# A change to a kernel

A Trainium2 kernel in raw Bass. Each change is traced through the code before it is run; then its result is given, and at the end why.

## The inputs

From the reference program:

~~~python
kernel_name = 'mk_seq_postln_d1_jaxref_r8_22b81a'
_drawn_inputs = setup_inputs
def setup_inputs(seed: int=0):
    np.random.seed(seed)
    _w = jnp.asarray
    def _L0_attn_setup():
        import jax, jax.numpy as jnp
        import numpy as np
        DIM = 512
        N_HEADS = 32
        N_KV_HEADS = 8
        HEAD_DIM = DIM // N_HEADS
        N_REP = N_HEADS // N_KV_HEADS
        ROPE_BASE = 500000.0
        B, S = (2, 256)
        def _rope_cos_sin(seq_len, head_dim):
            inv_freq = 1.0 / ROPE_BASE ** (jnp.arange(0, head_dim, 2, dtype=jnp.float32) / head_dim)
            t = jnp.arange(seq_len, dtype=jnp.float32)
            freqs = jnp.outer(t, inv_freq)
            return (jnp.cos(freqs), jnp.sin(freqs))
        def _apply_rope(x, cos, sin):
            half = x.shape[-1] // 2
            x1, x2 = (x[..., :half], x[..., half:])
            return jnp.concatenate([x1 * cos - x2 * sin, x2 * cos + x1 * sin], axis=-1)
        key = jax.random.key(seed)
        k1, k2, k3 = jax.random.split(key, 3)
        x = jax.random.normal(k1, (B, S, DIM), dtype=jnp.float32)
        qkv_out = (N_HEADS + 2 * N_KV_HEADS) * HEAD_DIM
        w_qkv = jax.random.normal(k2, (qkv_out, DIM), dtype=jnp.float32) * DIM ** (-0.5)
        w_o = jax.random.normal(k3, (DIM, DIM), dtype=jnp.float32) * DIM ** (-0.5)
        return {'x': x, 'w_qkv': w_qkv, 'w_o': w_o}
    _L0_attn_in = _L0_attn_setup()
    def _L0_ffn_setup():
        import jax, jax.numpy as jnp
        import numpy as np
        B, S, D, O, E, R = (4, 256, 512, 512, 8, 16)
        SCALING = 32.0 / 16.0
        MAX_THRESHOLD = 0.125
        key = jax.random.key(seed)
        ks = jax.random.split(key, 8)
        return {'x': jax.random.normal(ks[0], (B, S, D), jnp.float32), 'W_base': jax.random.normal(ks[1], (O, D), jnp.float32) * (1.0 / np.sqrt(D)), 'b_base': jax.random.normal(ks[2], (O,), jnp.float32) * 0.02, 'W_gate': jax.random.normal(ks[3], (E, D), jnp.float32) * (1.0 / np.sqrt(D)), 'W_thr': jax.random.normal(ks[4], (D,), jnp.float32) * (1.0 / np.sqrt(D)), 'b_thr': jax.random.normal(ks[5], (1,), jnp.float32) * 0.02, 'A_w': jax.random.normal(ks[6], (E, R, D), jnp.float32) * (1.0 / np.sqrt(D)), 'B_w': jax.random.normal(ks[7], (E, O, R), jnp.float32) * (1.0 / np.sqrt(R))}
    _L0_ffn_in = _L0_ffn_setup()
    _d = {'L0_attn_x': _L0_attn_in['x'], 'L0_attn_w_qkv': _L0_attn_in['w_qkv'], 'L0_attn_w_o': _L0_attn_in['w_o'], 'L0_ffn_W_base': _L0_ffn_in['W_base'], 'L0_ffn_b_base': _L0_ffn_in['b_base'], 'L0_ffn_W_gate': _L0_ffn_in['W_gate'], 'L0_ffn_W_thr': _L0_ffn_in['W_thr'], 'L0_ffn_b_thr': _L0_ffn_in['b_thr'], 'L0_ffn_A_w': _L0_ffn_in['A_w'], 'L0_ffn_B_w': _L0_ffn_in['B_w']}
    _x0 = _d['L0_attn_x']
    _d['L0_attn_x'] = jax.random.normal(jax.random.fold_in(jax.random.key(seed), 1), (4, 256, 512), dtype=_x0.dtype)
    del _x0
    return _d
def setup_inputs(seed=0):
    import zlib
    import numpy as np
    out = dict(_drawn_inputs(seed))
    spreads = {}
    factors = {'L0_ffn_b_base': 5.53}
    for name, (base, spread) in spreads.items():
        noise = np.random.default_rng([zlib.crc32(name.encode()), seed]).standard_normal(out[name].shape)
        drawn = base * np.exp(spread * noise) if base else spread * noise
        out[name] = jnp.asarray(drawn.astype(out[name].dtype))
    for name, factor in factors.items():
        out[name] = (out[name] * factor).astype(out[name].dtype)
    return out
~~~

## The kernel

This version passes the check below. Parts that the changes do not touch are left out, as marked.

~~~python
from contextlib import ExitStack
import math
import concourse.bass as bass
from concourse import mybir
F32 = mybir.dt.float32
F32R = mybir.dt.float32r
BF16 = mybir.dt.bfloat16
F16 = mybir.dt.float16
ALU = mybir.AluOpType
ACT = mybir.ActivationFunctionType
AX = mybir.AxisListType
P = 128
B, S, D = 4, 256, 512
NT = S // P
KC = D // P
G, R, DH = 8, 4, 16
H = G * R
QK = (R + 1) * P
QKV = QK + G * DH
E, LR = 8, 16
AG = E * LR + E + 2
EPS = 1e-5
SCALING = 2.0
MAX_THRESHOLD = 0.125
SCALE = 1.0 / math.sqrt(DH)
Q_PARTS = (0, 1, 0, 1, 2, 0)
K_PARTS = (0, 0, 1, 1, 0, 2)
ROWS = 16 * len(Q_PARTS)
PAIRS = G // 2
QUAD = 2 * DH
UNITS = B * G
PCOLS = R * S + R * P
MASKED = -1e37
WARM_UP = 56
WAIT_WARM = 130
PROBS = 3
KEEP = 24
GROUP = 2
GROUPS = G // GROUP
V_RING = 3
LAG_ST, LAG_PV = 4, 5
STEPS = UNITS + LAG_PV
PLAN = {
# ... lines 44 to 55 left out
SPLIT_STEP = {(1, 0): 2, (1, 1): 3, (1, 2): 5, (2, 0): 8, (2, 1): 9, (2, 2): 11, (3, 0): 14, (3, 1): 15, (3, 2): 19}
FILL_STEP = {1: 5, 2: 11, 3: 20}
CHUNK_STEP = (1, 2, 4, 5, 6, 7, 8, 10, 11, 12)
KINDS = {"q": "qkv", "w": "wo", "y": "yT", "a": "adapt", "f": "ffn", "h": "hT"}
X_TOK_STEP = (11, 20, 28, 33)
def build(nc, xT, x, wqkv, wo, wb, ag, bw, bbase, bthr, tab, out):
    ctx = ExitStack()
    with ctx:
        def sb(name, shape, dt):
            return ctx.enter_context(nc.sbuf_tensor(name, shape, dt))
        def sem(name):
            return ctx.enter_context(nc.semaphore(name))
        raw = sb("raw", [P, 3 * QKV], F32)
        s_buf, y_buf = (raw[:, i * NT * D:(i + 1) * NT * D].rearrange("p (t d) -> p t d", t=NT) for i in range(2))
        h_w = raw[:, 2 * NT * D:2 * NT * D + NT * E * LR].rearrange("p (t n) -> p t n", t=NT)
# ... lines 71 to 98 left out
        mean_var = sb("mean_var", [P, NT, 2], F32)
        var_eps = sb("var_eps", [P, NT], F32)
        rstd = sb("rstd", [P, NT], F32)
# ... lines 102 to 112 left out
        late_hT = [spare_hi[:, 2 * KC * S + i * S:2 * KC * S + (i + 1) * S].rearrange("p (t q) -> p t q", t=NT)
                   for i in range(2)]
        ident = sb("ident", [P, P], F32)
# ... lines 116 to 120 left out
        half = sb("half", [P, NT], F32)
        score = [ctx.enter_context(nc.psum_tensor(f"score{i}", [P, 512], F32)) for i in range(2)]
        st = [ctx.enter_context(nc.psum_tensor(f"st{i}", [P, 512], F32)) for i in range(2)]
        o_ps = ctx.enter_context(nc.psum_tensor("o_ps", [P, 512], F32))
        accs = [ctx.enter_context(nc.psum_tensor(f"acc{i}", [P, 512], F32)) for i in range(2)]
        turn_ps = ctx.enter_context(nc.psum_tensor("turn", [P, 512], F32))
        raw_in = [sem(f"raw_in{i}") for i in range(3)]
        raw_hi = sem("raw_hi")
        raw_lo = sem("raw_lo")
        first_in = [sem(f"first_in{i}") for i in range(4)]
        xT_in, x_in, small_in, tab_in = sem("xT_in"), sem("x_in"), sem("small_in"), sem("tab_in")
        xT_hi_done, xT_lo_done = sem("xT_hi_done"), sem("xT_lo_done")
        consts, ones = sem("consts"), sem("ones")
        acc_full, acc_free, h_copied = sem("acc_full"), sem("acc_free"), sem("h_copied")
        turn_full, turn_free = sem("turn_full"), sem("turn_free")
        swap_done, rope_done, rest_done = sem("swap_done"), sem("rope_done"), sem("rest_done")
        v_step = sem("v_step")
        part_done = [sem(f"part_done{i}") for i in range(3)]
        aug_in = [sem(f"aug_in{i}") for i in range(2)]
        max_in = [sem(f"max_in{i}") for i in range(2)]
        score_full, score_free = sem("score_full"), sem("score_free")
        st_full, exp_done, masked = sem("st_full"), sem("exp_done"), sem("masked")
        pv_done, o_read, attn_done, attn_hi, attn_lo = sem("pv_done"), sem("o_read"), sem("attn_done"), sem("attn_hi"), sem("attn_lo")
        turn_hi = sem("turn_hi")
        stat_done, rstd_done, ln_done, yb_done = sem("stat_done"), sem("rstd_done"), sem("ln_done"), sem("yb_done")
        gate_act, gate_dve, hw_done = sem("gate_act"), sem("gate_dve"), sem("hw_done")
        dve_chain, pool_chain = sem("dve_chain"), sem("pool_chain")
        stored = [sem(f"stored{i}") for i in range(NT)]
        def s_of(b):
            return late_s if b % 2 else s_buf
        def y_of(b):
            return late_y if b % 2 else y_buf
        def yT_of(b):
            return late_yT if b % 2 else (yT_hi, yT_lo)
        def hT_of(b):
            return late_hT if b % 2 else (hT_hi, hT_lo)
        LN, EVAC = ("wo", "ffn"), ("qkv", "wo", "ffn")
        ACC, TURN = ("qkv", "wo", "adapt", "ffn"), ("max", "yT", "hT")
        def pieces(j, late):
            found = []
            for word in PLAN.get(j, "|").split("|")[late].split():
                name, _, q = word.partition(".")
                found.append(((KINDS[name[0]], int(name[1]), int(name[2])), int(q) if q else None))
            return found
        def turns(j, late):
            now = [task for task, q in pieces(j, late) if q is None]
            if not late and j % GROUP == 0 and 0 < j <= UNITS:
                now.insert(0, ("max", (j - 1) // G, (j // GROUP - 1) % GROUPS))
            return now
        def dense_of(j):
            return [task for late in (False, True) for task, q in pieces(j, late) if q == 3]
# ... lines 172 to 174 left out
        def nth(task, kinds):
            return sum(t[0] in kinds for t in order[:order.index(task)])
# ... lines 177 to 184 left out
        def bank(task):
            return banks[task]
        def last_user(task):
            users = [t for t in begun if banks[t] is banks[task]]
            i = users.index(task)
            return users[i - 1] if i else None
# ... lines 191 to 199 left out
        def held(n):
            if n < first_chunks:
                place = (raw[:, 0:2 * S], raw[:, 2 * S:4 * S], raw[:, 4 * S:8 * S], x_tok[:, :, :].rearrange("p t d -> p (t d)"))[n]
                return place.rearrange("p (k n) -> p k n", n=S)
            return raw[:, slot(n) * QKV:slot(n) * QKV + chunks[n][1]]
        def slot(n):
            return (n - first_chunks) % 3
        def landed(n):
            return first_in[n] if n < first_chunks else raw_in[slot(n)]
        def arrived(n):
            return 16 if n < first_chunks else 16 * ((n - first_chunks) // 3 + 1)
        def turned_pair(n):
            if n == 0 or n > 2:
                return swapped[:, :], roped_cos[:, :]
            return prob[:, n - 1, 0:2 * S], prob[:, n - 1, 2 * S:4 * S]
        chunk_step = {n: CHUNK_STEP[n - first_chunks] for n in range(first_chunks, len(chunks))}
        first_step = {b: min(j for j in PLAN if f"q{b}0.0" in PLAN[j]) for b in (2, 3)}
        def copies(b):
            return 2 * len(Q_PARTS) * (b // 2 + 1) + (Q_PARTS.count(0) if b % 2 == 0 else 0)
        block = ctx.enter_context(nc.Block())
        @block.sync
        def _(sp):
            def load_chunk(n):
                if n >= first_chunks:
                    sp.wait_ge(raw_lo, max(n - 2, first_chunks))
                sp.dma_start(held(n), chunks[n][0]).then_inc(landed(n), 16)
            def load_xT(b):
                if b:
                    sp.wait_ge(xT_lo_done, b)
                sp.dma_start(xT_raw[:, :, :], xT[b]).then_inc(xT_in, 16)
            def fill_aug(b, kinds):
                i = b % 2
                if b >= 2:
                    sp.wait_ge(st_full, 3 * G * (b - 1))
                for n in kinds:
                    sp.wait_ge(part_done[n], 3 * (b + 1))
                    for s in range(len(Q_PARTS)):
                        if Q_PARTS[s] == n:
# ... lines 238 to 242 left out
            def fill_first(tasks, kinds):
                heads = slice(2 * tasks[0], 2 * tasks[-1] + 2)
                for n in kinds:
                    sp.wait_ge(part_done[n], tasks[-1] + 1)
                    for s in range(len(Q_PARTS)):
                        if Q_PARTS[s] == n:
                            q = q_aug[0][s:ROWS:len(Q_PARTS), :, :].rearrange("p (g r) t -> p g r t", r=R)
                            sp.dma_start(q[:, :, heads, :], part[n][:, heads, :]).then_inc(aug_in[0], 16)
            def fill_max(b, k):
                n = GROUPS * b + k
                sp.wait_ge(turn_free, nth(("max", b, k), TURN) + 1)
                for c in range(2):
                    sp.dma_start(q_aug[b % 2][ROWS + c:ROWS + c + 1, GROUP * R * k:GROUP * R * (k + 1), :],
                                 m_part[c][:, :]).then_inc(max_in[n % 2], 16)
            load_xT(0)
            for n in range(first_chunks):
                load_chunk(n)
            sp.dma_start(tables[:, :, :], tab).then_inc(tab_in, 16)
            load_xT(1)
            sp.dma_start(b_row[:, :], bbase).then_inc(small_in, 16)
            sp.dma_start(b_thr[:, :], bthr).then_inc(small_in, 16)
            fill_first((0,), (0,))
            fill_first((1,), (0,))
            fill_first((0, 1), (1,))
            sp.wait_ge(part_done[0], 3)
            for s in range(len(K_PARTS)):
                if K_PARTS[s] == 0:
                    sp.dma_start(k_aug[0][s:ROWS:len(K_PARTS), :, :], part[0][:, R, :]).then_inc(aug_in[0], 16)
            fill_first((0, 1), (2,))
            def store(b, t):
                sp.wait_ge(ln_done, nth(("ffn", b, t), LN) + 1)
                sp.dma_start(out[b][:, t, :], s_of(b)[:, t, :]).then_inc(stored[t], 16)
            for j in range(STEPS):
                for n in chunk_step:
                    if chunk_step[n] == j + 1:
                        load_chunk(n)
                for b in range(B):
                    if b > 1 and j == max(first_step[b] - 4, 0):
                        load_xT(b)
                    if j == X_TOK_STEP[b]:
                        if b:
                            sp.wait_ge(acc_free, nth(("wo", b - 1, 1), EVAC) + 1)
                        sp.dma_start(x_tok[:, :, :], x[b]).then_inc(x_in, 16)
                for kind, b, t in turns(j, False):
                    if kind == "max":
                        fill_max(b, t)
                for b in range(1, B):
                    if j == FILL_STEP[b]:
                        fill_aug(b, (0,))
                    if j == FILL_STEP[b] + 1:
                        fill_aug(b, (1, 2))
                for kind, b, t in dense_of(j - 2):
                    if kind == "ffn":
                        store(b, t)
            for kind, b, t in dense_of(STEPS - 1) + dense_of(STEPS):
                if kind == "ffn":
                    store(b, t)
            for t in range(NT):
                sp.wait_ge(stored[t], 16 * B)
        @block.tensor
        def _(pe):
            def take(task, kinds, full, free):
                n = nth(task, kinds)
                if n:
                    pe.wait_ge(free, n)
            def three(dst, a_hi, a_lo, b_hi, b_lo, first, last):
                pe.matmul(dst, a_hi, b_hi, start=first, stop=False)
                pe.matmul(dst, a_hi, b_lo, start=False, stop=False)
                return pe.matmul(dst, a_lo, b_hi, start=False, stop=last)
            def bank_free(task):
                owner = last_user(task)
                if owner is None:
                    if task in tail:
                        pe.wait_ge(score_free, 3 * UNITS)
                elif owner[0] == "adapt":
                    pe.wait_ge(h_copied, owner[1] + 1)
                else:
                    pe.wait_ge(acc_free, nth(owner, EVAC) + 1)
            def dense_quarter(task, q):
                kind, b, t = task
# ... lines 323 to 346 left out
                elif kind == "adapt":
                    tt = q // 2
                    pe.wait_ge(turn_free, nth(("yT", b, tt), TURN) + 1)
                    for k in (2 * (q % 2), 2 * (q % 2) + 1):
                        if b == 0 and q == 0:
# ... lines 352 to 354 left out
                else:
# ... lines 356 to 363 left out
                    else:
                        if q == 0:
                            pe.wait_ge(turn_free, nth(("yT", b, t), TURN) + 1)
                        last = three(acc[:, :], yT_of(b)[0][:, t, q, :], yT_of(b)[1][:, t, q, :], wb_hi[:, q, :], wb_lo[:, q, :],
                                     q == 0, False)
                    if kind == "ffn" and q == KC - 1 and b < B - 1:
                        pe.wait_ge(turn_free, nth(("hT", b, t), TURN) + 1)
                        last = three(acc[:, :], hT_of(b)[0][:, t, :], hT_of(b)[1][:, t, :], bw_hi[:, :], bw_lo[:, :], False, True)
                if q == 3 and not (kind == "ffn" and b == B - 1):
                    last.then_inc(acc_full, 1)
            def adapters(t):
                pe.wait_ge(turn_free, nth(("hT", B - 1, t), TURN) + 1)
                three(bank(("ffn", B - 1, t))[:, :], late_hT[0][:, t, :], late_hT[1][:, t, :], bw_hi[:, :], bw_lo[:, :],
                      False, True).then_inc(acc_full, 1)
# ... lines 378 to 428 left out
                        last = pe.matmul(o_ps[QUAD * r:QUAD * (r + 1), odd * S + kb * P:(odd + 1) * S],
                                         v_one[:, b % V_RING, kb, g, :], (late if kb else early)[:, r, :],
                                         start=(not odd and kb == 0), stop=True, skip_group_check=True)
                last.then_inc(pv_done, 1)
            def max_turn(b, k):
                take(("max", b, k), TURN, turn_full, turn_free)
                pe.wait_ge(score_free, 3 * GROUP * (GROUPS * b + k + 1))
                pe.transpose(turn_ps[0:NT * GROUP * R, 0:P], neg_max[:, (GROUPS * b + k) % 2, :, :].rearrange("p h t -> p (h t)"),
                             ident[:, :]).then_inc(turn_full, 1)
            def turn_rows(task, src, ready, count):
                take(task, TURN, turn_full, turn_free)
                pe.wait_ge(ready, count)
                for k in range(KC):
                    last = pe.transpose(turn_ps[:, k * P:(k + 1) * P], src[:, k * P:(k + 1) * P], ident[:, :])
                last.then_inc(turn_full, 1)
            def turn(task):
                kind, b, t = task
                if kind == "max":
                    max_turn(b, t)
                if kind == "yT":
                    turn_rows(task, y_of(b)[:, t, :], ln_done, nth(("wo", b, t), LN) + 1)
                if kind == "hT":
                    take(task, TURN, turn_full, turn_free)
                    pe.wait_ge(hw_done, b + 1)
                    pe.transpose(turn_ps[:, 0:P], h_w[:, t, :], ident[:, :]).then_inc(turn_full, 1)
            def keep_warm(task):
                bank_free(task)
                for _ in range(KEEP):
                    pe.matmul(bank(task)[:, 0:P], ident_b[:, :], ident_b[:, :], start=True, stop=True)
            def dense(j, late):
                for task, q in pieces(j, late):
                    if q is None:
                        turn(task)
                    else:
                        dense_quarter(task, q)
            pe.wait_ge(consts, 2)
            for _ in range(WARM_UP):
                pe.matmul(score[0][:, 0:P], ident_b[:, :], ident_b[:, :], start=True, stop=True)
            for i in range(3):
                for q in range(4):
                    dense_quarter(("qkv", 0, i), q)
            for _ in range(WAIT_WARM):
                pe.matmul(score[1][:, 0:P], ident_b[:, :], ident_b[:, :], start=True, stop=True)
            for j in range(STEPS):
                first, second, third = j < UNITS, 0 <= j - LAG_ST < UNITS, 0 <= j - LAG_PV < UNITS
                if second:
                    scores_t(j - LAG_ST, 0)
# ... lines 476 to 496 left out
        def _(act):
            def high(n):
                act.wait_ge(landed(n), arrived(n))
                _, _, hi, _, scale = chunks[n]
                act.activation(hi, held(n), ACT.Copy, scale=scale).then_inc(raw_hi, 1)
            def x_high(b):
                act.wait_ge(xT_in, 16 * (b + 1))
                if b:
                    act.wait_ge(acc_full, nth(("qkv", b - 1, 2), ACC) + 1)
                act.activation(xT_hi[:, :, :], xT_raw[:, :, :], ACT.Copy).then_inc(xT_hi_done, 1)
            def qkv(b, i):
                acc = bank(("qkv", b, i))
# ... lines 509 to 513 left out
                swapped = turned_pair(n)[0]
                act.activation(swapped[0:64, 0:w], acc[64:128, 0:w], ACT.Copy).then_inc(swap_done, 1)
                act.activation(swapped[64:128, 0:w], acc[0:64, 0:w], ACT.Copy).then_inc(swap_done, 1)
                if i == 2:
                    if b >= V_RING:
# ... lines 519 to 521 left out
                    act.activation(v_one[:, b % V_RING, :, :, 0:DH].rearrange("p t g d -> p (t g) d"),
                                   acc[:, S:2 * S].rearrange("p (n d) -> p n d", d=DH), ACT.Copy).then_inc(v_step, 1)
            def exps(u, n):
                i = u % PROBS
                if u >= PROBS and n == 0:
                    act.wait_ge(pv_done, u - PROBS + 1)
                use = 3 * u + n
                act.wait_ge(st_full, use + 1)
                act.activation(prob[:, i, n * 512:(n + 1) * 512], st[use % 2][:, :], ACT.Exp, scale=SCALE).then_inc(exp_done, 1)
            def attn_high(n):
                b, pair = divmod(n, PAIRS)
                act.wait_ge(attn_done, n + 1)
                if b >= 2 and pair == 0:
                    act.wait_ge(acc_full, nth(("wo", b - 2, NT - 1), ACC) + 1)
                act.activation(aT_hi[:, b % 2, pair, :], attn[:, n % 2, :], ACT.Copy).then_inc(attn_hi, 1)
            def turned(task):
                kind, b, t = task
                act.wait_ge(turn_full, nth(task, TURN) + 1)
                if b >= 2:
                    act.wait_ge(acc_full, nth(("ffn", b - 2, t), ACC) + 1)
                act.activation(yT_of(b)[0][:, t, :, :].rearrange("p k q -> p (k q)"), turn_ps[:, :], ACT.Copy).then_inc(turn_hi, 1)
            def h_turned(task):
                kind, b, t = task
                act.wait_ge(turn_full, nth(task, TURN) + 1)
                if b >= 2:
                    act.wait_ge(acc_full, nth(("ffn", b - 2, t), ACC) + 1)
                act.activation(hT_of(b)[0][:, t, :], turn_ps[:, 0:P], ACT.Copy).then_inc(turn_hi, 1)
            def adapt(task):
                kind, b, t = task
                act.wait_ge(acc_full, nth(task, ACC) + 1)
                if b:
                    act.wait_ge(hw_done, b)
                act.activation(h_raw[:, :, :], bank(task)[:, :].rearrange("p (t n) -> p t n", t=NT)[:, :, 0:AG],
                               ACT.Copy).then_inc(h_copied, 1)
            def normalize(n, src, dst, t):
                act.wait_ge(rstd_done, n + 1)
                act.activation(dst, src, ACT.Identity, bias=shift[:, t:t + 1],
                               scale=rstd[:, t:t + 1]).then_inc(ln_done, 1)
            def turn(task):
                if task[0] == "yT":
                    turned(task)
                if task[0] == "hT":
                    h_turned(task)
            def gate(b):
                act.wait_ge(gate_dve, b + 1)
                if b == 0:
                    act.wait_ge(consts, 4)
                for t in range(NT):
                    act.activation(gate_e[:, t, :], h_raw[:, t, E * LR:E * LR + E], ACT.Exp, bias=neg_top[:, t:t + 1],
                                   accum_out=gate_c[:, 0, t:t + 1]).then_inc(gate_act, 1)
                act.activation(gate_c[:, 1, :], h_raw[:, :, AG - 2], ACT.Exp, scale=-1.0,
                               bias=b_thr[:, 0:1]).then_inc(gate_act, 1)
            def tiles_of(i):
                return slice(2 * i, min(2 * i + 2, R + 1))
            def split_first(b, i):
                act.wait_ge(rope_done, 3 * b + i + 1)
                if b:
                    act.wait_ge(aug_in[(b - 1) % 2], 16 * copies(b - 1))
                act.activation(part[0][:, tiles_of(i), :], qk[:, tiles_of(i), :], ACT.Copy).then_inc(part_done[0], 1)
            def split_second(b, i):
                act.wait_ge(rest_done, 3 * b + i + 1)
                act.activation(part[1][:, tiles_of(i), :], qk[:, tiles_of(i), :], ACT.Copy).then_inc(part_done[1], 1)
            x_high(0)
            for n in range(first_chunks):
                high(n)
            qkv(0, 0)
            split_first(0, 0)
            qkv(0, 1)
            split_second(0, 0)
            split_first(0, 1)
            qkv(0, 2)
            split_second(0, 1)
            split_first(0, 2)
            split_second(0, 2)
            for n in (1, 2):
                act.wait_ge(part_done[n], 3)
                for s in range(len(K_PARTS)):
                    if K_PARTS[s] == n:
                        act.dma_start(k_aug[0][s:ROWS:len(K_PARTS), :, :], part[n][:, R, :]).then_inc(aug_in[0], 16)
            x_high(1)
            def layer_norm(task):
                kind, b, t = task
                if kind == "wo":
                    normalize(nth(task, LN), s_of(b)[:, t, :], y_of(b)[:, t, :], t)
                if kind == "ffn":
                    normalize(nth(task, LN), y_of(b)[:, t, :], s_of(b)[:, t, :], t)
            for j in range(STEPS):
                second = 0 <= j - LAG_ST < UNITS
                if second:
                    exps(j - LAG_ST, 0)
                    exps(j - LAG_ST, 1)
                for task in dense_of(j - 2):
                    layer_norm(task)
                if second:
                    exps(j - LAG_ST, 2)
                for task in turns(j, False):
                    turn(task)
                for kind, b, t in dense_of(j - 1):
                    if kind == "qkv":
                        qkv(b, t)
                    if kind == "adapt":
                        adapt((kind, b, t))
                if j < STEPS - 1 and 0 <= j - LAG_PV - 1 and (j - LAG_PV - 1) % 2:
                    attn_high((j - LAG_PV - 1) // 2)
                for b in range(1, B):
                    for i in range(3):
                        if SPLIT_STEP[b, i] == j - 1:
                            split_second(b, i)
                for b in range(1, B):
                    for i in range(3):
                        if SPLIT_STEP[b, i] == j:
                            split_first(b, i)
                for kind, b, t in dense_of(j - 1):
                    if kind == "adapt":
                        gate(b)
                if j == STEPS - 1:
                    attn_high((j - LAG_PV) // 2)
                for n in chunk_step:
                    if chunk_step[n] == j:
                        high(n)
                for b in range(2, B):
                    if j == first_step[b] - 2:
                        x_high(b)
            b = B - 1
            turn(("hT", b - 1, 0))
            layer_norm(("wo", b, 0))
            turn(("yT", b, 0))
            turn(("hT", b - 1, 1))
            layer_norm(("wo", b, 1))
            turn(("yT", b, 1))
            layer_norm(("ffn", b - 1, 0))
            adapt(("adapt", b, 0))
            gate(b)
            turn(("hT", b, 0))
            turn(("hT", b, 1))
            layer_norm(("ffn", b - 1, 1))
            layer_norm(("ffn", b, 0))
            layer_norm(("ffn", b, 1))
        @block.vector
        def _(dve):
            links = [0]
            def link(ins):
                links[0] += 1
                ins.then_inc(dve_chain, 1)
                dve.wait_ge(dve_chain, links[0])
            def low(n):
                dve.wait_ge(raw_hi, n + 1)
                _, _, hi, lo, scale = chunks[n]
                dve.scalar_tensor_tensor(lo, held(n), scale, hi.bitcast(F32), ALU.mult,
                                         ALU.subtract).then_inc(raw_lo, 1)
            def x_low(b):
                dve.wait_ge(xT_hi_done, b + 1)
                dve.tensor_tensor(xT_lo[:, :, :], xT_raw[:, :, :], xT_hi[:, :, :].bitcast(F32),
                                  ALU.subtract).then_inc(xT_lo_done, 1)
            def qkv(b, i):
                n = 3 * b + i
                acc = bank(("qkv", b, i))
                dve.wait_ge(acc_full, nth(("qkv", b, i), ACC) + 1)
                if n == 0:
# ... lines 681 to 692 left out
            def maximum(u, i):
                b, g = divmod(u, G)
                n = u // GROUP
                if u % GROUP == 0 and i == 0 and n >= 2:
                    dve.wait_ge(turn_full, nth(("max", (n - 2) // GROUPS, (n - 2) % GROUPS), TURN) + 1)
                t, first, heads = ((0, 0, 4), (1, 0, 2), (1, 2, 2))[i]
                use = 3 * u + i
                dve.wait_ge(score_full, use + 1)
                at = R * (g % GROUP) + first
                dve.tensor_reduce(neg_max[:, n % 2, at:at + heads, t],
                                  score[use % 2][:, :].rearrange("p (h k) -> p h k", h=heads), AX.X, ALU.max,
                                  negate=True).then_inc(score_free, 1)
            def max_parts(b, k):
                n = GROUPS * b + k
                dve.wait_ge(turn_full, nth(("max", b, k), TURN) + 1)
                if n:
                    dve.wait_ge(max_in[(n - 1) % 2], 32 * ((n - 1) // 2 + 1))
                src = turn_ps[0:NT * GROUP * R, 0:P]
                link(dve.tensor_copy(m_part[0][:, :], src))
                dve.tensor_tensor(m_part[1][:, :], src, m_part[0][:, :], ALU.subtract).then_inc(turn_free, 1)
            def normalize(n):
                dve.wait_ge(pv_done, 2 * n + 2)
                dve.transpose(o_turn[:, :, :, :].rearrange("p o k c -> p (o k c)"), o_ps[:, :]).then_inc(o_read, 1)
                dve.wait_ge(o_read, n + 1)
                link(dve.reciprocal(o_inv[:, :, :], o_turn[:, :, :, DH]))
                o_norm = o_turn[:, 0, :, :]
                link(dve.tensor_tensor(o_norm.rearrange("p k (o d) -> p k o d", o=2), o_turn[:, :, :, 0:DH].rearrange("p o k d -> p k o d"),
                                       o_inv[:, :, :].rearrange("p o k -> p k o").unsqueeze(3).broadcast_to(
                                           [P, S // QUAD, 2, DH]), ALU.mult))
                if n >= 2:
                    dve.wait_ge(attn_lo, n - 1)
                dve.transpose(attn[:, n % 2, :], o_norm.rearrange("p k c -> p (k c)")).then_inc(attn_done, 1)
            def turned(task):
                kind, b, t = task
                dve.wait_ge(turn_hi, nth(task, ("yT", "hT")) + 1)
                if kind == "hT":
                    hi, lo, src = hT_of(b)[0][:, t, :], hT_of(b)[1][:, t, :], turn_ps[:, 0:P]
                else:
                    hi, lo = (x_[:, t, :, :].rearrange("p k q -> p (k q)") for x_ in yT_of(b))
                    src = turn_ps[:, :]
                dve.tensor_tensor(lo, src, hi.bitcast(F32), ALU.subtract).then_inc(turn_free, 1)
            def residual(task):
                kind, b, t = task
                dve.wait_ge(acc_full, nth(task, ACC) + 1)
                if nth(task, LN) >= 2:
                    dve.wait_ge(ln_done, nth(task, LN) - 1)
                if kind == "wo":
                    dve.wait_ge(x_in, 16 * (b + 1))
                    if b >= 2:
                        dve.wait_ge(stored[t], 16 * (b - 1))
                    res, dst = x_tok[:, t, :], s_of(b)[:, t, :]
                else:
                    dve.wait_ge(yb_done, NT * b + t + 1)
                    res, dst = s_of(b)[:, t, :], y_of(b)[:, t, :]
                dve.tensor_tensor(dst, bank(task)[:, :], res, ALU.add).then_inc(acc_free, 1)
            def moments(task):
                kind, b, t = task
                dve.wait_ge(acc_free, nth(task, EVAC) + 1)
                link(dve.bn_stats(stats[:, t, :], (s_of(b) if kind == "wo" else y_of(b))[:, t, :]))
                dve.bn_aggr(mean_var[:, t, :], stats[:, t, :]).then_inc(stat_done, 1)
            def chained(ins):
                links[0] += 1
                ins.then_inc(dve_chain, 1)
            def after_chained():
                dve.wait_ge(dve_chain, links[0])
            wide = [P, NT, E]
            def gate_top(b):
                dve.wait_ge(h_copied, b + 1)
                dve.tensor_reduce(neg_top[:, :], h_raw[:, :, E * LR:E * LR + E], AX.X, ALU.max,
                                  negate=True).then_inc(gate_dve, 1)
            def gate_one(b):
                dve.wait_ge(gate_act, 3 * (b + 1))
                chained(dve.tensor_scalar(gate_c[:, 1, :], gate_c[:, 1, :], 1.0, None, ALU.add))
            def gate_inverse(b):
                after_chained()
                link(dve.reciprocal(gate_r[:, :, :], gate_c[:, :, :]))
                dve.tensor_scalar(gate_t[:, :], gate_r[:, 1, :], MAX_THRESHOLD, None, ALU.mult)
                chained(dve.tensor_tensor(gate_w[:, :, :], gate_e[:, :, :],
                                          gate_r[:, 0, :].unsqueeze(2).broadcast_to(wide), ALU.mult))
            def gate_threshold(b):
                after_chained()
                link(dve.tensor_tensor(gate_w[:, :, :], gate_w[:, :, :],
                                       gate_t[:, :].unsqueeze(2).broadcast_to(wide), ALU.subtract))
                chained(dve.tensor_scalar(gate_w[:, :, :], gate_w[:, :, :], 0.0, None, ALU.max))
            def gate_sum(b):
                after_chained()
                link(dve.tensor_reduce(w_sum[:, :], gate_w[:, :, :], AX.X, ALU.add))
                chained(dve.scalar_tensor_tensor(w_sum[:, :], w_sum[:, :], 0.0, w_sum[:, :], ALU.is_equal, ALU.add))
            def gate_weights(b):
                after_chained()
                link(dve.reciprocal(w_inv[:, :], w_sum[:, :]))
                link(dve.tensor_tensor(gate_w[:, :, :], gate_w[:, :, :],
                                       w_inv[:, :].unsqueeze(2).broadcast_to(wide), ALU.mult))
                if b:
                    dve.wait_ge(turn_full, nth(("hT", b - 1, NT - 1), TURN) + 1)
                for t in range(NT):
                    ins = dve.tensor_tensor(h_w[:, t, :].rearrange("p (e r) -> p e r", e=E),
                                            h_raw[:, t, 0:E * LR].rearrange("p (e r) -> p e r", e=E),
                                            gate_w[:, t, :].unsqueeze(2).broadcast_to([P, E, LR]), ALU.mult)
                ins.then_inc(hw_done, 1)
            def turn(task):
                if task[0] == "max":
                    max_parts(task[1], task[2])
                else:
                    turned(task)
            def rotate(i):
                tiles = 2 if i < 2 else 1
                sin = tables[:, 1:2, :].broadcast_to([P, tiles, S])
                swapped = turned_pair(i)[0]
                swap = swapped[:, 0:tiles * S].rearrange("p (i t) -> p i t", i=tiles)
                chained(dve.tensor_tensor(swap, swap, sin, ALU.mult))
            def rotate_add(i):
                tiles = 2 if i < 2 else 1
                swapped, roped_cos = turned_pair(i)
                after_chained()
                dve.tensor_tensor(qk[:, 2 * i:2 * i + tiles, :].rearrange("p i t -> p (i t)"), roped_cos[:, 0:tiles * S],
                                  swapped[:, 0:tiles * S], ALU.add).then_inc(rope_done, 1)
            def split_first(i):
                c = slice(2 * i, min(2 * i + 2, R + 1))
                dve.wait_ge(part_done[0], i + 1)
                dve.tensor_tensor(qk[:, c, :], qk[:, c, :], part[0][:, c, :], ALU.subtract).then_inc(rest_done, 1)
            for i in range(2):
                dve.memset(k_aug[i][ROWS:ROWS + 2, :, :], 1.0).then_inc(ones, 1)
            x_low(0)
            for n in range(first_chunks):
                low(n)
            qkv(0, 0)
            rotate(0)
            rotate_add(0)
            qkv(0, 1)
            rotate(1)
            split_first(0)
            rotate_add(1)
            qkv(0, 2)
            rotate(2)
            split_first(1)
            rotate_add(2)
            split_first(2)
            x_low(1)
            def statistics(task):
                residual(task)
                moments(task)
            for j in range(STEPS):
                first = j < UNITS
                gates = [b for kind, b, t in dense_of(j - 1) if kind == "adapt"]
                if first:
                    maximum(j, 0)
                    maximum(j, 1)
                for task in turns(j, False):
                    if task[0] == "max":
                        turn(task)
                if j >= UNITS and (j - LAG_PV) % 2 and j < STEPS - 1:
                    normalize((j - LAG_PV) // 2)
                for b in gates:
                    gate_top(b)
                for task in dense_of(j - 1):
                    if task[0] in LN:
                        statistics(task)
                for task in turns(j, False):
                    if task[0] == "hT":
                        turn(task)
                if first:
                    maximum(j, 2)
                for task in turns(j, False):
# ... lines 857 to 872 left out
                    normalize((j - LAG_PV) // 2)
                for kind, b, t in dense_of(j - 2):
                    if kind == "adapt":
                        gate_sum(b)
                        gate_weights(b)
            b = B - 1
            gate_sum(b - 1)
            gate_weights(b - 1)
            statistics(("wo", b, 0))
            turn(("hT", b - 1, 0))
            statistics(("wo", b, 1))
            turn(("yT", b, 0))
            turn(("hT", b - 1, 1))
            turn(("yT", b, 1))
            statistics(("ffn", b - 1, 0))
            gate_top(b)
            gate_one(b)
            gate_inverse(b)
            gate_threshold(b)
            gate_sum(b)
            gate_weights(b)
            residual(("ffn", b - 1, 1))
            turn(("hT", b, 0))
            turn(("hT", b, 1))
            moments(("ffn", b - 1, 1))
            statistics(("ffn", b, 0))
            statistics(("ffn", b, 1))
        @block.gpsimd
        def _(pool):
            links = [0]
            def link(ins):
                links[0] += 1
                ins.then_inc(pool_chain, 1)
                pool.wait_ge(pool_chain, links[0])
            link(pool.memset(ident[:, :], 1.0))
            link(pool.memset(mask_b[:, :], 0.0))
            link(pool.memset(ident_b[:, :], 1.0))
            diagonal = dict(compare_op=ALU.is_equal, fill=0.0, base=0, pattern=[[-1, P]], channel_multiplier=1)
            pool.affine_select(out=ident[:, :], in_=ident[:, :], **diagonal).then_inc(consts, 1)
            pool.affine_select(out=ident_b[:, :], in_=ident_b[:, :], **diagonal).then_inc(consts, 1)
            pool.affine_select(out=mask_b[:, :], in_=mask_b[:, :], compare_op=ALU.is_ge, fill=MASKED, base=0,
                               pattern=[[-1, P]], channel_multiplier=1).then_inc(consts, 1)
            pool.memset(half[:, :], -0.5)
            pool.memset(v_one[:, :, :, :, :], 1.0).then_inc(consts, 1)
            pool.wait_ge(small_in, 32)
            pool.tensor_scalar(b_thr[:, :], b_thr[:, :], -1.0, 0.0, ALU.mult, ALU.add).then_inc(consts, 1)
            def qkv(b, i):
                n = 3 * b + i
                tiles = 2 if i < 2 else 1
# ... lines 922 to 929 left out
                pool.tensor_tensor(qk[:, 2 * i:2 * i + tiles, :].rearrange("p i t -> p (i t)"), roped_cos[:, 0:w],
                                   swapped[:, 0:w], ALU.add).then_inc(rope_done, 1)
            def split_first(b, i):
                c = slice(2 * i, min(2 * i + 2, R + 1))
                pool.wait_ge(part_done[0], 3 * b + i + 1)
                pool.tensor_tensor(qk[:, c, :], qk[:, c, :], part[0][:, c, :], ALU.subtract).then_inc(rest_done, 1)
            def split_second(b, i):
                c = slice(2 * i, min(2 * i + 2, R + 1))
                pool.wait_ge(part_done[1], 3 * b + i + 1)
                pool.wait_ge(rest_done, 3 * b + i + 1)
                pool.tensor_tensor(part[2][:, c, :], qk[:, c, :], part[1][:, c, :], ALU.subtract).then_inc(part_done[2], 1)
            def mask(u):
                i = u % PROBS
                for c, width in ((0, S), (R * S, P)):
                    pool.wait_ge(exp_done, 3 * u + (3 if c else 2))
                    v = prob[:, i, c:c + R * width].rearrange("p (r q) -> p r q", r=R)[:, :, 0:P]
                    pool.affine_select(out=v, in_=v, compare_op=ALU.is_ge, fill=0.0, base=0,
                                       pattern=[[0, R], [1, P]], channel_multiplier=-1).then_inc(masked, 1)
            def attn_low(n):
                b, pair = divmod(n, PAIRS)
                pool.wait_ge(attn_hi, n + 1)
                pool.tensor_tensor(aT_lo[:, b % 2, pair, :], attn[:, n % 2, :], aT_hi[:, b % 2, pair, :].bitcast(F32),
                                   ALU.subtract).then_inc(attn_lo, 1)
            def inverse_deviation(n, t):
                pool.wait_ge(stat_done, n + 1)
                link(pool.tensor_scalar(var_eps[:, t:t + 1], mean_var[:, t, 1:2], EPS, 0.0, ALU.add, ALU.add))
                link(pool.tensor_tensor(rstd[:, t:t + 1], var_eps[:, t:t + 1], half[:, t:t + 1], ALU.pow))
                pool.tensor_scalar(shift[:, t:t + 1], mean_var[:, t, 0:1], rstd[:, t:t + 1], -1.0, ALU.mult,
                                   ALU.mult).then_inc(rstd_done, 1)
            split_second(0, 0)
            split_second(0, 1)
            split_second(0, 2)
            def add_bias(b, t):
                pool.wait_ge(ln_done, nth(("wo", b, t), LN) + 1)
                pool.tensor_tensor(s_of(b)[:, t, :], y_of(b)[:, t, :], b_row[:, :], ALU.add).then_inc(yb_done, 1)
            for j in range(STEPS):
                if 0 <= j - LAG_ST < UNITS:
# ... lines 967 to 974 left out
                        qkv(b, t)
                for b in range(1, B):
                    for i in range(3):
                        if SPLIT_STEP[b, i] == j - 1:
                            split_second(b, i)
                for b in range(1, B):
                    for i in range(3):
                        if SPLIT_STEP[b, i] == j:
                            split_first(b, i)
                for task in dense_of(j - 1):
                    if task[0] in LN:
                        inverse_deviation(nth(task, LN), task[2])
                if j == STEPS - 1:
                    attn_low((j - LAG_PV) // 2)
            b = B - 1
            for t in range(NT):
                inverse_deviation(nth(("wo", b, t), LN), t)
            add_bias(b, 0)
            inverse_deviation(nth(("ffn", b - 1, 0), LN), 0)
            add_bias(b, 1)
            inverse_deviation(nth(("ffn", b - 1, 1), LN), 1)
            for t in range(NT):
                inverse_deviation(nth(("ffn", b, t), LN), t)
def kernel(L0_attn_x, L0_attn_w_qkv, L0_attn_w_o, L0_ffn_W_base, L0_ffn_b_base, L0_ffn_W_gate, L0_ffn_W_thr,
           L0_ffn_b_thr, L0_ffn_A_w, L0_ffn_B_w):
    import numpy as np
    import concourse.bacc as bacc
    from concourse.bass_utils import run_bass_kernel_spmd
    x = np.asarray(L0_attn_x)
    half_, freq, group = np.meshgrid(np.arange(2), np.arange(DH // 2), np.arange(G), indexing="ij")
    within = half_ * (DH // 2) + freq
    cols = [((R * group + r) * DH + within).ravel() for r in range(R)]
    cols += [(H * DH + group * DH + within).ravel(), np.arange(H * DH + G * DH, H * DH + 2 * G * DH)]
    cols = np.concatenate(cols)
    def chunked(w):
        return np.ascontiguousarray(w.T.reshape(KC, P, w.shape[0]).transpose(1, 0, 2))
    a_w = np.asarray(L0_ffn_A_w).reshape(E * LR, D)
    adapter = np.concatenate([a_w, np.asarray(L0_ffn_W_gate), np.asarray(L0_ffn_W_thr)[None],
                              np.zeros((1, D), np.float32)])
    quad, odd, dim = np.meshgrid(np.arange(R), np.arange(2), np.arange(DH), indexing="ij")
    rows = np.concatenate([((R * (2 * pair + odd) + quad) * DH + dim).ravel() for pair in range(PAIRS)])
    inv_freq = (1.0 / 500000.0 ** (np.arange(0, DH, 2, dtype=np.float32) / np.float32(DH))).astype(np.float32)
    angle = np.outer(np.arange(S, dtype=np.float32), inv_freq).astype(np.float32)
    cos, sin = np.cos(angle), np.sin(angle)
    f = freq.ravel()
    sign = np.where(half_.ravel() == 0, -1.0, 1.0).astype(np.float32)
    tab = np.stack([cos[:, f].T, sin[:, f].T * sign[:, None]], axis=1).astype(np.float32)
    arrays = {
        "xT": np.ascontiguousarray(x.reshape(B, S, KC, P).transpose(0, 3, 2, 1)),
        "x": np.ascontiguousarray(x),
        "wqkv": chunked(np.asarray(L0_attn_w_qkv)[cols]),
        "wo": chunked(np.asarray(L0_attn_w_o)[:, rows]),
        "wb": chunked(np.asarray(L0_ffn_W_base)),
        "ag": chunked(adapter).reshape(P, KC * AG),
        "bw": np.ascontiguousarray(np.asarray(L0_ffn_B_w).transpose(0, 2, 1).reshape(E * LR, D)),
        "bbase": np.ascontiguousarray(np.broadcast_to(np.asarray(L0_ffn_b_base), (P, D))),
        "bthr": np.ascontiguousarray(np.broadcast_to(np.asarray(L0_ffn_b_thr), (P, 1))),
        "tab": np.ascontiguousarray(tab),
    }
    nc = bacc.Bacc("TRN2", target_bir_lowering=False, num_devices=1)
    aps = {n: nc.dram_tensor(f"in_{n}", a.shape, mybir.dt.from_np(a.dtype), kind="ExternalInput").ap()
           for n, a in arrays.items()}
    out = nc.dram_tensor("out", (B, S, D), F32, kind="ExternalOutput").ap()
    by_row = "b (t p) d -> b p t d"
    build(nc, aps["xT"], aps["x"].rearrange(by_row, p=P), aps["wqkv"], aps["wo"], aps["wb"], aps["ag"], aps["bw"],
          aps["bbase"], aps["bthr"], aps["tab"], out.rearrange(by_row, p=P))
    r = run_bass_kernel_spmd(nc, [{f"in_{n}": a for n, a in arrays.items()}], core_ids=[0])
    return r.results[0]["out"]
~~~

## The check

Each version is built for the chip and then run in the instruction-level simulator with its race detector on. The run must end, and the outputs must be finite and agree with the reference within bounds. A version can fail by a data race, a semaphore race, a deadlock, NaN or inf, wrong values, a read of memory that it has not written, or a refusal by the build. The simulator fills memory that was never written with NaN and refuses most reads of bytes that still belong to an earlier tile.

## Change 1, to the kernel above

~~~diff
--- before.py
+++ after.py
@@ -144,6 +144,7 @@
         turn_hi = sem("turn_hi")
         stat_done, rstd_done, ln_done, yb_done = sem("stat_done"), sem("rstd_done"), sem("ln_done"), sem("yb_done")
         gate_act, gate_dve, hw_done = sem("gate_act"), sem("gate_dve"), sem("hw_done")
+        var_done = sem("var_done")
         dve_chain, pool_chain = sem("dve_chain"), sem("pool_chain")
         stored = [sem(f"stored{i}") for i in range(NT)]
         def s_of(b):
@@ -447,10 +448,12 @@
                     max_turn(b, t)
                 if kind == "yT":
                     turn_rows(task, y_of(b)[:, t, :], ln_done, nth(("wo", b, t), LN) + 1)
-                if kind == "hT":
+                if kind == "hT" and (b, t) != (B - 1, 1):
                     take(task, TURN, turn_full, turn_free)
                     pe.wait_ge(hw_done, b + 1)
                     pe.transpose(turn_ps[:, 0:P], h_w[:, t, :], ident[:, :]).then_inc(turn_full, 1)
+                if kind == "hT" and (b, t) == (B - 1, 1):
+                    pe.transpose(turn_ps[:, P:2 * P], h_w[:, t, :], ident[:, :]).then_inc(turn_full, 1)
             def keep_warm(task):
                 bank_free(task)
                 for _ in range(KEEP):
@@ -605,6 +608,9 @@
                     normalize(nth(task, LN), s_of(b)[:, t, :], y_of(b)[:, t, :], t)
                 if kind == "ffn":
                     normalize(nth(task, LN), y_of(b)[:, t, :], s_of(b)[:, t, :], t)
+            def last_h_turned():
+                act.wait_ge(turn_full, nth(("hT", B - 1, 1), TURN) + 1)
+                act.activation(late_hT[0][:, :, :].rearrange("p t q -> p (t q)"), turn_ps[:, 0:2 * P], ACT.Copy).then_inc(turn_hi, 2)
             for j in range(STEPS):
                 second = 0 <= j - LAG_ST < UNITS
                 if second:
@@ -649,14 +655,12 @@
             turn(("hT", b - 1, 1))
             layer_norm(("wo", b, 1))
             turn(("yT", b, 1))
-            layer_norm(("ffn", b - 1, 0))
             adapt(("adapt", b, 0))
             gate(b)
-            turn(("hT", b, 0))
-            turn(("hT", b, 1))
+            layer_norm(("ffn", b - 1, 0))
+            last_h_turned()
             layer_norm(("ffn", b - 1, 1))
             layer_norm(("ffn", b, 0))
-            layer_norm(("ffn", b, 1))
         @block.vector
         def _(dve):
             links = [0]
@@ -832,6 +836,19 @@
             def statistics(task):
                 residual(task)
                 moments(task)
+            def last_h_low():
+                dve.wait_ge(turn_hi, nth(("hT", B - 1, 1), ("yT", "hT")) + 1)
+                hi, lo = (x_[:, :, :].rearrange("p t q -> p (t q)") for x_ in late_hT)
+                dve.tensor_tensor(lo, turn_ps[:, 0:2 * P], hi.bitcast(F32), ALU.subtract).then_inc(turn_free, 2)
+            def variance(task):
+                n, t = nth(task, LN), task[2]
+                dve.wait_ge(stat_done, n + 1)
+                dve.tensor_scalar(var_eps[:, t:t + 1], mean_var[:, t, 1:2], EPS, 0.0, ALU.add, ALU.add).then_inc(var_done, 1)
+            def last_normalize(task):
+                kind, b, t = task
+                dve.wait_ge(rstd_done, nth(task, LN) + 1)
+                dve.tensor_scalar(s_of(b)[:, t, :], y_of(b)[:, t, :], mean_var[:, t, 0:1], rstd[:, t:t + 1], ALU.subtract,
+                                  ALU.mult).then_inc(ln_done, 1)
             for j in range(STEPS):
                 first = j < UNITS
                 gates = [b for kind, b, t in dense_of(j - 1) if kind == "adapt"]
@@ -891,12 +908,12 @@
             gate_threshold(b)
             gate_sum(b)
             gate_weights(b)
-            residual(("ffn", b - 1, 1))
-            turn(("hT", b, 0))
-            turn(("hT", b, 1))
-            moments(("ffn", b - 1, 1))
+            statistics(("ffn", b - 1, 1))
+            last_h_low()
             statistics(("ffn", b, 0))
             statistics(("ffn", b, 1))
+            variance(("ffn", b, 1))
+            last_normalize(("ffn", b, 1))
         @block.gpsimd
         def _(pool):
             links = [0]
@@ -993,8 +1010,9 @@
             inverse_deviation(nth(("ffn", b - 1, 0), LN), 0)
             add_bias(b, 1)
             inverse_deviation(nth(("ffn", b - 1, 1), LN), 1)
-            for t in range(NT):
-                inverse_deviation(nth(("ffn", b, t), LN), t)
+            inverse_deviation(nth(("ffn", b, 0), LN), 0)
+            pool.wait_ge(var_done, 1)
+            pool.tensor_tensor(rstd[:, 1:2], var_eps[:, 1:2], half[:, 1:2], ALU.pow).then_inc(rstd_done, 1)
 def kernel(L0_attn_x, L0_attn_w_qkv, L0_attn_w_o, L0_ffn_W_base, L0_ffn_b_base, L0_ffn_W_gate, L0_ffn_W_thr,
            L0_ffn_b_thr, L0_ffn_A_w, L0_ffn_B_w):
     import numpy as np
~~~

### Trace

1. Hunks in order.
 - New semaphore `var_done`.
 - PE `turn`: hT (3,1) loses `take` and the `hw_done` wait and goes to `turn_ps[:, P:2 * P]`.
 - ACT: `last_h_turned` copies 256 columns of `turn_ps` to `late_hT[0]`, `turn_hi` +2.
 - ACT tail: adapt and gate come before ffn (2,0); the two hT turns become one; `layer_norm(("ffn", 3, 1))` is removed.
 - DVE: `last_h_low` (`turn_free` +2), `variance` (`var_eps`, `var_done`), and `last_normalize` (`late_s`, `ln_done`).
 - DVE tail: `statistics(("ffn", 2, 1))` unsplit, one low part, then variance and normalize of ffn (3,1).
 - Pool tail: `inverse_deviation` only for ffn (3,0); for ffn (3,1) it waits `var_done` and computes only `rstd[:, 1:2]`.

2. PE transpose without waits. hT (3,0) waits `turn_free` for every earlier turn, so the whole turn bank is evacuated, columns 128 to 255 included. It also waits `hw_done` 4, and that increment sits on the last `h_w` write for t = 1. If (3,1) follows (3,0) on PE, both conditions hold for it. The PE tail that makes the calls is left out, so its position relative to `adapters` cannot be read. Matmuls complete in issue order, so the second `turn_full` increment covers both.

3. Could ACT read the bank while PE writes it? `act.wait_ge(turn_full, nth(("hT", B - 1, 1), TURN) + 1)` needs both transposes. DVE then waits `turn_hi` for the last hT; the counter stands two lower until ACT's single +2, so the threshold means the copy has finished. `turn_free` +2 releases both `adapters(0)` and `adapters(1)`. The bank has no overlapping readers there.

4. Shapes. `late_hT` views are S = 256 columns as t = 2 by 128, so the flattened view is contiguous and equals `turn_ps[:, 0:256]`. Both PSUM reads have one PSUM input; `hi` is SBUF. The removed write-after-read wait was `acc_full` for ffn (1,t). ACT's earlier `turn(("yT", 3, 1))` waits `acc_full` for ffn (1,1), which covers both tiles of the old `late_hT`, given that ffn (1,0) precedes ffn (1,1) in the order.

5. ACT order: is there a cycle? The 16 LN tasks end wo (3,0) = 10, wo (3,1) = 11, ffn (2,0) = 12, ffn (2,1) = 13, ffn (3,0) = 14, ffn (3,1) = 15, as the tail sequences show. `residual` waits `ln_done >= nth - 1`. For ffn (2,0) that is 11, wo (3,0), before adapt on ACT. For ffn (2,1) it is 12, wo (3,1), also earlier. So gate_top, after statistics ffn (2,0), is not blocked by the delayed layer norm. ffn (3,0) needs 13, which ACT gives after gate. ffn (3,1) needs 14, given after `last_h_turned`, whose PE input depends on `hw_done` and not on those residuals. No cycle appears in the printed lines.

6. `variance` writes `var_eps[:, 1]`, last used by Pool for ffn (2,1). Pool linked its pow, then `rstd_done` 14, ACT normalized and raised `ln_done` to 14, and DVE's residual of ffn (3,1) waited for that 14. The write is ordered. Pool's new `rstd[:, 1]` write follows `var_done`, hence the same chain, hence ACT's last read of that column. `mean_var[:, 1]` is covered by `stat_done` 16, and `half` was written at Pool's start.

7. `last_normalize` operands: source and destination in SBUF, two fp32 [P,1] scalars of the same dtype, both allowed. `(y - mean) * rstd` equals the earlier shift form. `rstd_done` 16 comes only from the Pool pow after 15. The residual's own read of `late_s` is complete through `acc_free`, waited for in `moments`.

8. Who increments `ln_done` now? ACT up to and including ffn (3,0), and DVE for ffn (3,1). The waits in `store` are `ln_done >= 15` for (3,0) and 16 for (3,1). Is DVE's increment ordered after ACT's fifteenth? ACT's fifteenth is `normalize` after `rstd_done >= 15`, and it is ACT's last instruction.

9. Follow DVE's chain to its increment: residual of ffn (3,1) waits `ln_done >= 14` (ffn (2,1) only); moments wait `acc_free`; variance waits `stat_done` 16; last_normalize waits `rstd_done` 16. Pool reaches 16 after its own `rstd_done` 15 and `var_done` 1. None of these waits for ACT's normalize of ffn (3,0). The only printed waiter on a value above 14 is `sp.wait_ge(ln_done, nth(("ffn", b, t), LN) + 1)` on SP, which feeds nothing back to DVE.

10. So after value 14 two increments on separate engines can arrive in either order. If ACT is slow, DVE's makes 15, and SP's wait for (3,0) passes although ACT may still be writing `late_s[:, 0]`. The ≥16 wait for (3,1) needs both and is safe. In time DVE has a residual, statistics, a variance, a Pool hop and a normalize to go, so ACT probably arrives first and the values come out right; that is timing, not order. The Trainium skill, on its overview of the architecture, says engines run in parallel and synchronize only through semaphores, and no semaphore covers this pair.

11. Could another shared counter excuse it? `rope_done` changes from DVE to Pool between batches, but `split_first` on ACT for b = 0 and the qkv sequence sit between the phases; `ln_done` at 15 has no such intermediate. `turn_hi`, `turn_free` and `rstd_done` stay single-engine. `var_done` has one increment and one wait.

12. Ranking: space, shapes, the turn bank and the counts of the merged hT copy hold on the printed lines, with the unseen PE tail order a small remaining risk of deadlock. The unordered pair on `ln_done` stands on every schedule as a missing order: the wait for 15 can be met by either ACT's or DVE's increment. A detector of such waits should report a semaphore race at the end of the kernel; the unprotected store of `late_s[:, 0]` is the data-race face of the same fault. The forecast is a semaphore race.

Verdict before the run: it fails with a semaphore race (chance of passing: 8 in 100).

### Result

The version failed with a semaphore race.

~~~text
SemaphoreRace: DVE (I-3749) increments semaphore 146:ln_done from 15 to 16 and is not ordered after SP (I-220)'s wait for it >= 15, which can be met by Activation (I-2954) (incremented it to 15) and also by this update: on hardware the wait may pass after either.
~~~

## Trying a fix

Steps 8 to 10 found this fault: SP (I-220) waits for `ln_done` >= 15, which Activation (I-2954) or DVE (I-3749) can meet. A repair must order DVE's increment after Activation's fifteenth; a wait in `last_normalize` does so and keeps the normalize on DVE.

~~~diff
--- before.py
+++ after.py
@@ -848,4 +848,5 @@
                 kind, b, t = task
                 dve.wait_ge(rstd_done, nth(task, LN) + 1)
+                dve.wait_ge(ln_done, nth(task, LN))
                 dve.tensor_scalar(s_of(b)[:, t, :], y_of(b)[:, t, :], mean_var[:, t, 0:1], rstd[:, t:t + 1], ALU.subtract,
                                   ALU.mult).then_inc(ln_done, 1)
~~~

The new wait is for 15, which only Activation's increments can supply, so DVE's sixteenth follows the increments that SP's wait counts. Activation's fifteenth needs `rstd_done` 15, which rests on statistics that DVE has already issued, so no cycle arises. No space or count changes. What remains is a fault hidden behind this one, such as the unseen PE tail or the merged hT turn, though its printed counts hold. A pass is expected. Chance of passing: 91 in 100.

The patched version passed the check.

The run confirms that the one wait ends the semaphore race; the patched version was not run on a chip. It cures the fault but adds more order than needed: the wait stands before the `tensor_scalar`, so the last normalize on DVE can no longer overlap ACT's normalize of ffn (3,0). The try's "A repair must order DVE's increment after Activation's fifteenth" is too strong: a semaphore of its own for `last_normalize`, awaited in SP's store of (3,1), would do too.

## Why change 1 failed

The rule behind the message: an increment that a wait for at least a count did not count is safe when it is ordered after the wait, or after the increments that the wait counted. It races when it is ordered after neither and can meet the wait in place of a counted one, as DVE's increment here. Before the change ACT made all the `ln_done` increments in one queue.

A chip could be harmed too: if DVE came first, SP could store `late_s[:, 0]` before ACT had written it. That order is not run.

The trace in hindsight. The forecast of a semaphore race was right, and steps 8 to 10 decided it. The LN numbers 10 to 15 rest on the left-out `order`, but the message's step from 15 to 16 and its wait for 15 agree with them. The PE tail order in step 2 and the Pool `qkv` lines behind step 11 are left out; the patched version keeps those lines, and its run shows no fault there in the simulator. The early store of `late_s[:, 0]`, named in steps 10 and 12, is excluded in the patched version, because DVE raises `ln_done` only after ACT's fifteenth increment.

To carry over. When a change moves a producer of a counted semaphore to another engine, check every wait for at least a count that does not count one of the increments: if that increment can meet the wait in place of a counted one, it must be ordered after the wait or after the increments that the wait counts. If it is ordered after neither, add one of these orders, for instance by a wait for the earlier count before the increment, or give the moved producer its own semaphore.
